# A change to a kernel

A Trainium2 kernel in raw Bass. Each change is traced through the code before it is run; then its result is given, and at the end why.

## The inputs

From the reference program:

~~~python
kernel_name = 'mk_perceiver_d1_seqx_r4_1cd5a0'
~~~

The reference program's inputs, by name, type and shape:

~~~text
x: float32 [4, 64, 256]
ctx_512: float32 [4, 1024, 128]
L0_xattn_Wq: float32 [256, 1024]
L0_xattn_Wk: float32 [128, 1024]
L0_xattn_Wv: float32 [128, 1024]
L0_xattn_Wo: float32 [1024, 256]
L0_xattn_bo: float32 [256]
L0_attn_k: float32 [2048, 256]
L0_attn_v: float32 [2048, 256]
L0_ffn_router_w: float32 [8, 256]
L0_ffn_w1: float32 [8, 256, 1024]
L0_ffn_b1: float32 [8, 1024]
L0_ffn_w2: float32 [8, 1024, 256]
L0_ffn_b2: float32 [8, 256]
~~~

## The kernel

This version passes the check below. Parts that the changes do not touch are left out, as marked.

~~~python
from contextlib import ExitStack
import concourse.bass as bass
# ... lines 3 to 14 stand in the diff
    INNER = wq.shape[1]
    HD = 64
    H = INNER // HD
    NBANK = bank_k.shape[0]
    E, _, HID = w1.shape
    CAP = int(SEQ * 2.0 / E) + 1
    TOK = B * SEQ
    NJ = TOK // P
    DC = D // P
    KC = KEYS // P
    MC = INNER // P
    NB = NBANK // P
    HC = HID // P
    TPB = H * SEQ // P
    TILES = B * TPB
    GT = 4
    GROUPS = TILES // GT
    SLOTS = 2 * CAP
    AS = NJ * SLOTS
    RING = 4
    with ExitStack() as stack:
        def sb(name, shape, dt=F32):
            return stack.enter_context(nc.sbuf_tensor(name, shape, dt))
        def sem(name):
            return stack.enter_context(nc.semaphore(name))
# ... lines 40 to 60 stand in the diff
        v_sb = sb("v_sb", [P, NB, D])
        ident = sb("ident", [P, P])
        rw_sb = sb("rw_sb", [E, D])
        rwT = sb("rwT", [P, DC, E])
        b1_sb = sb("b1_sb", [E * HC, P])
        b1T = sb("b1T", [P, E * HC])
        earlier = sb("earlier", [P, P])
        later = sb("later", [P, P])
        slot_no = sb("slot_no", [P, NJ, AS])
# ... lines 70 to 75 left out
        nmax = sb("nmax", [P, TILES])
        den = sb("den", [P, TILES])
        rden = sb("rden", [P, TILES])
# ... lines 79 to 82 left out
        lexp = sb("lexp", [P, NJ, E])
        lsum = sb("lsum", [P, NJ])
        lrec = sb("lrec", [P, NJ])
        prob = sb("prob", [P, NJ, E])
        rank_ge = sb("rank_ge", [P, NJ, E])
        rank_gt = sb("rank_gt", [P, NJ, E])
# ... lines 89 to 105 stand in the diff
        at = 0
        def carve(n):
            nonlocal at
# ... lines 109 to 115 stand in the diff
        h_in = region_t[:, 1024:1024 + 2 * HC * AS].rearrange("p (n m s) -> p n m s", n=2, m=HC)
        h_act = region_t[:, 4096:4096 + 2 * HC * AS].rearrange("p (n m s) -> p n m s", n=2, m=HC)
        fin = region_t[:, 6144:6144 + NJ * D].rearrange("p (j d) -> p j d", j=NJ)
        ps = stack.enter_context(nc.psum_tensor("ps", [P, 2, 4 * BANK], F32))
        def bank(r, n, width=BANK):
            return ps[:, r, n * BANK:n * BANK + width]
        def score_ps(g):
            return ps[:, 0, (g % 2) * KEYS:(g % 2 + 1) * KEYS]
        TURN0, TURN1, PV, MISC = range(4)
        x_in, wk_in, wq_in, wv_in, wo_in, bo_in = (sem(f"{n}_in") for n in ("x", "wk", "wq", "wv", "wo", "bo"))
        ctx_ld = [sem(f"ctx{b}_in") for b in range(B)]
        rw_in, b1_in, b2_in, k_in, v_in = (sem(f"{n}_in") for n in ("rw", "b1", "b2", "k", "v"))
        w1_in = [sem(f"w1_slot{n}_in") for n in range(RING)]
        w2_in = [sem(f"w2_slot{n}_in") for n in range(RING)]
# ... lines 130 to 134 left out
        rstd_ok = sem("rstd_ok")
        normed = sem("normed")
# ... lines 137 to 142 stand in the diff
        scored = sem("scored")
        maxed = sem("maxed")
# ... lines 145 to 147 left out
        misc_act = sem("misc_act")
# ... lines 149 to 152 left out
        x1T_ps = sem("x1T_ps")
        x1T_ok = sem("x1T_ok")
        vp_ps = sem("vp_ps")
# ... lines 156 to 173 left out
        gather_act = sem("gather_act")
        hid_ps = sem("hid_ps")
        hid_in = sem("hid_in")
# ... lines 177 to 181 left out
        y_ok = sem("y_ok")
        mixed = sem("mixed")
# ... lines 184 to 190 stand in the diff
        pair_at, pairs = {}, 0
        for g in range(STEPS):
            if g >= 2:
                pair_at["p", g - 2] = pairs
                pairs += 1
# ... lines 196 to 201 stand in the diff
            return even(kind, n) + 1
        MISC_ORDER = [("r", 0), ("r", 1), ("r", 2), ("r", 3), ("r", 4), ("v", 0), ("v", 1), ("r", 5), ("r", 6), ("r", 7)]
        misc_no = {key: n for n, key in enumerate(MISC_ORDER)}
        block = stack.enter_context(nc.Block())
        @block.sync
        def _(sp):
            def expert(e):
                n = e % RING
                if e < RING:
                    if n == 1:
                        sp.wait_ge(turned, odd("k", 3) + 1)
                    if n == 2:
                        sp.wait_ge(pv_ps, GROUPS)
                    if n == 3:
# ... lines 216 to 238 stand in the diff
            sp.dma_start(b2_bc, b2.rearrange("(a e) d -> a e d", a=1).to_broadcast([AS, E, D])).then_inc(b2_in, 16)
            expert(2)
            for e in range(RING, E):
                expert(e)
            out_v = out.rearrange("(j b) s d -> j (b s) d", j=NJ)
            for j in range(NJ):
                sp.wait_ge(fin_ok, j + 1)
                sp.dma_start(out_v[j], fin[:, j]).then_inc(out_done, 16)
            sp.wait_ge(out_done, 16 * NJ)
        @block.gpsimd
        def _(pool):
# ... lines 250 to 255 left out
            def power():
                pool.tensor_tensor(rstd[:, lo:hi], vare[:, lo:hi], mhalf[:, 0:1].to_broadcast([P, hi - lo]),
                                   ALU.pow).then_inc(rstd_ok, 1)
            link(pool.memset(mhalf[:, :], -0.5))
            link(pool.memset(ident[:, :], 0.0))
            pool.affine_select(out=ident[:, :], in_=ident[:, :], compare_op=ALU.not_equal, fill=1.0,
                               base=0, pattern=[[-1, P]], channel_multiplier=1).then_inc(consts, 1)
# ... lines 263 to 268 stand in the diff
                pool.tensor_tensor(x1[:, j], x_sb[:, j], bo_bc[:, :], ALU.add).then_inc(resid, 1)
            for m, sign, rows, cols in ((earlier, 1, slice(64, P), slice(0, 64)), (later, -1, slice(0, 64), slice(64, P))):
# ... lines 271 to 276 left out
            for j in range(NJ):
                for n in range(2):
# ... lines 279 to 284 stand in the diff
                n += 1
                if kind == "ln":
                    pool.wait_ge(var_ok, n)
                    power()
                else:
                    pool.wait_ge(var_ok, n)
                    pool.tensor_tensor(rnorm[:, lo:hi], msq[:, lo:hi], mhalf[:, 0:1], ALU.pow).then_inc(rstd_ok, 1)
        @block.tensor
# ... lines 293 to 299 stand in the diff
                    mm = pe.transpose(dst, src, idn)
                mm.then_inc(turned, 1)
            def turn_pair(u, sources):
                for half in range(2):
                    turn(u + half, [(bank(1, half)[:, n * P:(n + 1) * P], src, ident[:, :])
# ... lines 305 to 360 stand in the diff
                turn_pair(even("p", g), [[probs[:, g % 3, c * P:(c + 1) * P] for c in range(4 * half, 4 * half + 4)]
                                         for half in range(2)])
            def spread_recip(k):
                pe.wait_ge(recip, k + 1)
                n = misc_no["r", k]
                if n:
                    pe.wait_ge(misc_act, n)
                if k == 5:
                    pe.wait_ge(x1_ok, 1)
                if k == 6:
                    pe.wait_ge(x1T_ok, 1)
                for q in range(GT):
                    g = GT * k + q
                    mm = pe.transpose(bank(1, MISC)[:, q * P:(q + 1) * P], rden[:, g:g + 1].to_broadcast([P, P]), ident[:, :])
                mm.then_inc(misc_ps, 1)
# ... lines 376 to 387 stand in the diff
                if j == 0 and half == 0:
                    pe.wait_ge(wv_in, 16)
                if half == 0:
                    pe.wait_ge(attended, 4 * j + 4)
                if j == 0:
                    dst = bank(1, MISC)
                    pe.wait_ge(misc_act, misc_no["v", half])
# ... lines 395 to 407 stand in the diff
                if j == 0:
                    pe.wait_ge(misc_act, misc_no["v", 1] + 1)
                else:
                    pe.wait_ge(vp_out, 2)
                    pe.wait_ge(misc_act, len(MISC_ORDER))
                for m in range(MC):
                    mm = pe.matmul(bank(1, MISC)[:, 0:D], aT[:, m, :], wo_sb[:, m, :], start=(m == 0), stop=(m == MC - 1))
                mm.then_inc(wo_ps, 1)
            def turn_x1(j):
                pe.wait_ge(normed, NJ + j + 1)
                dst = bank(1, MISC)
                if j:
                    pe.wait_ge(x1_ok, 2)
                for c in range(DC):
                    mm = pe.transpose(dst[:, c * P:(c + 1) * P], xn[:, j, c * P:(c + 1) * P], ident[:, :])
                mm.then_inc(x1T_ps, 1)
# ... lines 424 to 439 stand in the diff
                for u in range(4):
                    for n in range(4):
                        i = 4 * u + n
                        mm = pe.transpose(bank(j, u)[:, n * P:(n + 1) * P], act_bank[:, j, i * P:(i + 1) * P], ident[:, :])
                    mm.then_inc(actT_ps, 1)
            def bank_values(j):
# ... lines 446 to 448 left out
                for i in range(NB):
                    mm = pe.matmul(bank(j, 0)[:, 0:D], actT[:, j, i, :], v_sb[:, i, :], start=(i == 0), stop=(i == NB - 1))
                mm.then_inc(bank_out, 1)
            def turn_x2(j):
                pe.wait_ge(normed, 2 * NJ + j + 1)
                for c in range(DC):
                    mm = pe.transpose(bank(j, 1)[:, c * P:(c + 1) * P], xn[:, j, c * P:(c + 1) * P], ident[:, :])
                mm.then_inc(x2T_ps, 1)
            def router(j):
                pe.wait_ge(x2T_ok, j + 1)
                for c in range(DC):
                    mm = pe.matmul(bank(j, 1)[:, D:D + E], xT[:, c, j * P:(j + 1) * P], rwT[:, c, :],
                                   start=(c == 0), stop=(c == DC - 1))
                mm.then_inc(logit_ps, 1)
            def spread_prob(j):
                pe.wait_ge(prob_ok, j + 1)
                for e in range(E):
                    mm = pe.transpose(bank(j, 2 + e // 4)[:, (e % 4) * P:(e % 4 + 1) * P],
                                      prob[:, j, e:e + 1].to_broadcast([P, P]), ident[:, :])
                mm.then_inc(spread_ps, 1)
            def gather(j):
                pe.wait_ge(own_ok, j + 1)
                for c in range(DC):
                    mm = pe.matmul(bank(j, c)[:, 0:E * SLOTS], xn[:, j, c * P:(c + 1) * P], own[:, j],
# ... lines 473 to 489 stand in the diff
                pe.wait_ge(gated_ok, e + 1)
                if e:
                    pe.wait_ge(gatedT_ok, e)
                for j in range(NJ):
                    mm = pe.transpose(bank(1, 0)[0:AS, j * P:(j + 1) * P], gated[:, e % 2, j, :], ident[:, :])
                mm.then_inc(gatedT_ps, 1)
            def expert_down(e):
                n = e % RING
                pe.wait_ge(w2_in[n], 16 * (e // RING + 1))
# ... lines 499 to 501 left out
                for m in range(HC):
                    mm = pe.matmul(bank(1, 1)[0:AS, 0:D], h_act[:, e % 2, m, :], w2_sb[n][:, m, :],
                                   start=(m == 0), stop=(m == HC - 1))
                mm.then_inc(y_ps, 1)
            def mix(e):
                pe.wait_ge(y_ok, e + 1)
                pe.wait_ge(gatedT_ok, e + 1)
                for j in range(NJ):
                    mm = pe.matmul(bank(1, 2 + j)[:, 0:D], gatedT[:, e % 2, j * P:(j + 1) * P], y_sb[:, e % 2, :],
                                   start=(e == 0), stop=(e == E - 1))
                mm.then_inc(mixed, 1)
            for g in range(STEPS):
                if g >= 2:
                    turn_probs(g - 2)
                if g in extras:
                    kind, n = extras[g]
# ... lines 518 to 537 left out
                if g == 29:
                    pe.wait_ge(misc_act, misc_no["r", 5] + 1)
# ... lines 540 to 563 left out
            for e in range(E):
                if e + 1 < E:
# ... lines 566 to 568 left out
                if e + 1 < E:
                    turn_gated(e + 1)
                expert_down(e)
# ... lines 572 to 610 stand in the diff
                        act.wait_ge(turned, odd("p", g - 3) + 1)
                    act.activation(probs[:, g % 3, :], score_ps(g), ACT.Exp, bias=nmax[:, g:g + 1],
                                   accum_out=den[:, g:g + 1]).then_inc(exped, 1)
                if g >= 6 and (g - 6) % GT == 0:
                    recip_copy((g - 6) // GT)
# ... lines 616 to 623 stand in the diff
                    act.wait_ge(pv_ps, GROUPS)
                act.activation(act_bank[:, j, :], ps[:, j, :], ACT.Square, accum_out=ssq[:, j:j + 1]).then_inc(squared, 1)
            def bank_gelu(j):
                act.wait_ge(squared, j + 1)
                act.wait_ge(rstd_ok, (3, 6)[j])
                act.activation(act_bank[:, j, :], ps[:, j, :], ACT.Gelu, scale=rnorm[:, j:j + 1]).then_inc(gelued, 1)
            def bank_turned(j):
                for u in range(2):
                    act.wait_ge(actT_ps, 4 * j + u + 1)
                    act.copy(actT[:, j, 4 * u:4 * u + 4, :], bank(j, u)).then_inc(actT_act, 1)
            def x2_turned(j):
                act.wait_ge(x2T_ps, j + 1)
                act.copy(xT[:, :, j * P:(j + 1) * P], bank(j, 1, D)).then_inc(x2T_ok, 1)
            def router_exp(j):
                act.wait_ge(lmax_ok, j + 1)
                act.activation(lexp[:, j, :], bank(j, 1)[:, D:D + E], ACT.Exp, bias=lmax[:, j:j + 1],
                               accum_out=lsum[:, j:j + 1]).then_inc(lexp_ok, 1)
# ... lines 641 to 657 stand in the diff
            bank_turned(1)
            router_exp(0)
            x2_turned(1)
            router_exp(1)
# ... lines 662 to 667 stand in the diff
                act.copy(gatedT[:, e % 2, :], bank(1, 0)[0:AS, 0:TOK]).then_inc(gatedT_ok, 1)
                for half in range(2):
                    act.wait_ge(hid_in, 2 * e + half + 1)
                    if e >= 2:
                        act.wait_ge(y_ps, e - 1)
                    act.activation(h_act[:, e % 2, 4 * half:4 * half + 4, :], h_in[:, e % 2, 4 * half:4 * half + 4, :],
                                   ACT.Gelu).then_inc(hid_ok, 1)
        @block.vector
        def _(dve):
            steps = 0
            def link(ins):
                nonlocal steps
# ... lines 680 to 688 stand in the diff
                for j in js:
                    link(dve.bn_stats(bn6[:, j, :], src[:, j, :]))
# ... lines 691 to 693 left out
                dve.tensor_scalar(vare[:, js[0]:js[-1] + 1], mv[:, js[0]:js[-1] + 1, 1], EPS, None,
                                  ALU.add).then_inc(var_ok, 1)
                return variances
            def normalise(src, js, n):
                dve.wait_ge(rstd_ok, n)
                for j in js:
                    dve.tensor_scalar(xn[:, j, :], src[:, j, :], mv[:, j, 0:1], rstd[:, j:j + 1], ALU.subtract,
# ... lines 701 to 720 stand in the diff
                b, tq = divmod(k, 2)
# ... lines 722 to 727 stand in the diff
                dve.tensor_tensor(x1[:, j, :], bank(1, MISC)[:, 0:D], x1[:, j, :], ALU.add).then_inc(x1_ok, 1)
                dve.wait_ge(x1_ok, j + 1)
            def mean_square(j):
# ... lines 731 to 733 left out
                dve.tensor_scalar(msq[:, j:j + 1], ssq[:, j:j + 1], 1.0 / NBANK, None, ALU.mult).then_inc(var_ok, 1)
# ... lines 735 to 738 left out
            def residual2(j):
                dve.wait_ge(bank_out, j + 1)
                dve.tensor_tensor(x2[:, j, :], bank(j, 0)[:, 0:D], x1[:, j, :], ALU.add).then_inc(x2_ok, 1)
                dve.wait_ge(x2_ok, j + 1)
            def router_max(j):
                dve.wait_ge(logit_ps, j + 1)
                dve.tensor_reduce(lmax[:, j:j + 1], bank(j, 1)[:, D:D + E], AX.X, ALU.max, negate=True).then_inc(lmax_ok, 1)
            def router_prob(j):
                dve.wait_ge(lexp_ok, j + 1)
                link(dve.reciprocal(lrec[:, j:j + 1], lsum[:, j:j + 1]))
                dve.tensor_scalar(prob[:, j, :], lexp[:, j, :], lrec[:, j:j + 1], None, ALU.mult).then_inc(prob_ok, 1)
            def ranks(j):
                dve.wait_ge(spread_ps, j + 1)
                for e in range(E):
                    src = bank(j, 2 + e // 4)[:, (e % 4) * P:(e % 4 + 1) * P]
                    dve.scalar_tensor_tensor(out=compared[:, 0, e, :], in0=src, scalar=prob[:, j, e:e + 1], in1=earlier[:, :],
                                             op0=ALU.is_ge, op1=ALU.mult, accum_out=rank_ge[:, j, e:e + 1])
                    last = dve.scalar_tensor_tensor(out=compared[:, 1, e, :], in0=src, scalar=prob[:, j, e:e + 1],
                                                    in1=later[:, :], op0=ALU.is_gt, op1=ALU.mult,
                                                    accum_out=rank_gt[:, j, e:e + 1])
                link(last)
                link(dve.tensor_tensor(rank[:, j, :], rank_ge[:, j, :], rank_gt[:, j, :], ALU.add))
                dve.tensor_tensor(own[:, j], slot_no[:, j:j + 1, j * SLOTS:(j + 1) * SLOTS].to_broadcast([P, E, SLOTS]),
                                  rank[:, j, :].rearrange("p (e a) -> p e a", a=1).to_broadcast([P, E, SLOTS]),
                                  ALU.is_equal).then_inc(own_ok, 1)
            for g in range(STEPS):
                if g >= 10 and (g - 10) % GT == 0:
                    scale_attended((g - 10) // GT)
                if g >= 2:
# ... lines 768 to 780 stand in the diff
                if g >= 5 and (g - 5) % GT == 0:
                    k = (g - 5) // GT
                    dve.wait_ge(exped, GT * k + GT)
                    dve.reciprocal(rden[:, GT * k:GT * k + GT], den[:, GT * k:GT * k + GT]).then_inc(recip, 1)
                if g == 25:
                    residual1(0)
# ... lines 787 to 800 stand in the diff
            bank_turned(1)
# ... lines 802 to 804 left out
            normalise(x2, [1], variance(x2, [1]))
# ... lines 806 to 811 stand in the diff
                for j in range(NJ):
                    last = dve.tensor_scalar(gated[:, e % 2, j, :], slot_no[:, j, :], rank[:, j, e:e + 1],
                                             prob[:, j, e:e + 1], ALU.is_equal, ALU.mult)
                last.then_inc(gated_ok, 1)
            def add_b1(e):
                for half in range(2):
                    dve.wait_ge(hid_ps, 2 * e + half + 1)
# ... lines 819 to 834 stand in the diff
                    dve.wait_ge(mixed, e - 1)
                dve.tensor_tensor(y_sb[:, e % 2, :], bank(1, 1)[0:AS, 0:D], b2_bc[:, e, :], ALU.add).then_inc(y_ok, 1)
            dve.wait_ge(mixed, E)
            for j in range(NJ):
                dve.tensor_tensor(fin[:, j, :], bank(1, 2 + j)[:, 0:D], x2[:, j, :], ALU.add).then_inc(fin_ok, 1)
# ... lines 840 to 842 left out
def kernel(**inputs):
# ... lines 844 to 849 left out
    for name in _INS:
        a = _np.ascontiguousarray(inputs[name])
        arrays[f"in_{name}_dram"] = a
        args.append(nc.dram_tensor(f"in_{name}_dram", a.shape, _mybir.dt.from_np(a.dtype), kind="ExternalInput").ap())
# ... lines 854 to 860 left out
~~~

## The check

Each version is built for the chip and then run in the instruction-level simulator with its race detector on. The run must end, and the outputs must be finite and agree with the reference within bounds. A version can fail by a data race, a semaphore race, a deadlock, NaN or inf, wrong values, a read of memory that it has not written, or a refusal by the build. The simulator fills memory that was never written with NaN and refuses most reads of bytes that still belong to an earlier tile.

## Change 1, to the kernel above

~~~diff
--- before.py
+++ after.py
@@ -3,12 +3,16 @@
 from concourse import mybir
 F32 = mybir.dt.float32
 I32 = mybir.dt.int32
+F16 = mybir.dt.float16
 ALU = mybir.AluOpType
 ACT = mybir.ActivationFunctionType
 AX = mybir.AxisListType
 P = 128
 BANK = 512
 EPS = 1e-5
+PSCALE = 256.0
+WSCALE = 256.0
+PARTS = ((0, 0), (0, 1), (1, 0))
 def perceiver_kernel(nc, x, ctx_in, wq, wk, wv, wo, bo, bank_k, bank_v, router_w, w1, b1, w2, b2, out):
     B, SEQ, D = x.shape
     KEYS, CD = ctx_in.shape[1:]
@@ -40,21 +44,19 @@
         x_sb = sb("x_sb", [P, NJ, D])
         xn = sb("xn", [P, NJ, D])
         x1 = sb("x1", [P, NJ, D])
-        x2 = sb("x2", [P, NJ, D])
         xT = sb("xT", [P, DC, TOK])
         bo_bc = sb("bo_bc", [P, D])
         region_a = sb("region_a", [P, 4096])
         wk_sb = sb("wk_sb", [P, INNER])
-        wkT = sb("wkT", [P, MC, CD])
+        region_w = sb("region_w", [P, MC * CD])
+        ctx_in32 = sb("ctx_in32", [P, 2, KC, CD])
         wv_sb = sb("wv_sb", [P, INNER])
         wo_sb = sb("wo_sb", [P, MC, D])
         region_q = sb("region_q", [P, 4096])
         region_c = sb("region_c", [P, 4096])
-        ctxT = sb("ctxT", [P, 2, KEYS])
+        region_x = sb("region_x", [P, 2 * KEYS])
         region_p = sb("region_p", [P, 3 * KEYS])
         region_t = sb("region_t", [P, 8192])
-        rb = sb("rb", [P, BANK])
-        aT = sb("aT", [P, MC, P])
         region_0 = sb("region_0", [P, 4096])
         region_1 = sb("region_1", [P, 4096])
         region_k = sb("region_k", [P, 4096])
@@ -89,17 +91,26 @@
         rank = sb("rank", [P, NJ, E])
         wq_sb = region_a[:, 0:2048].rearrange("p (c n) -> p c n", c=DC)
         qhT = region_a[:, 2048:4096].rearrange("p (m t) -> p m t", m=MC)
-        compared = region_a[:, 0:2 * E * P].rearrange("p (n e t) -> p n e t", n=2, e=E)
+        compared = region_x[:, :].rearrange("p (n e t) -> p n e t", n=2, e=E)
         oT = region_a[:, :].rearrange("p (h t) -> p h t", h=H)
-        qt = region_q[:, :].rearrange("p (b h s) -> p b h s", b=B, h=H)
-        ctx_sb = region_c[:, :].rearrange("p (b c d) -> p b c d", b=B, c=KC)
+        x2 = x_sb
+        wkT = region_w[:, :].rearrange("p (m d) -> p m d", m=MC)
+        aT = region_w[:, :].rearrange("p (m t) -> p m t", m=MC)
+        rb = wk_sb[:, 0:BANK]
+        def halves(region, n=None):
+            return region.bitcast(F16).rearrange("p (w n) -> p w n", w=2)
+        qt = halves(region_q[:, :]).rearrange("p w (b h s) -> p w b h s", b=B, h=H)
+        ctx_sb = halves(region_c[:, :]).rearrange("p w (b c d) -> p w b c d", b=B, c=KC)
+        ctxT = halves(region_x[:, :]).rearrange("p w (n k) -> p w n k", n=2)
+        w1_split = halves(region_a[:, :]).rearrange("p w (n c h) -> p w n c h", n=2, c=DC)
         probs = region_p[:, :].rearrange("p (n k) -> p n k", n=3)
         b2_bc = region_p[0:AS, 0:E * D].rearrange("p (e d) -> p e d", e=E)
-        pT = region_t[:, :].rearrange("p (n c q) -> p n c q", n=2, c=KC)
+        pT = halves(region_t[:, :]).rearrange("p w (n c q) -> p w n c q", n=2, c=KC)
         act_bank = region_t[:, 0:4096].rearrange("p (j n) -> p j n", j=NJ)
         actT = region_t[:, 4096:8192].rearrange("p (j i t) -> p j i t", j=NJ, i=NB)
         k_sb = region_1[:, :].rearrange("p (i d) -> p i d", i=NB)
-        kT = region_k[:, :].rearrange("p (c n) -> p c n", c=DC)
+        kT = halves(region_k[:, :]).rearrange("p w (c n) -> p w c n", c=DC)
+        xT_split = halves(wk_sb[:, BANK:BANK + DC * TOK]).rearrange("p w (c t) -> p w c t", c=DC)
         rings = [region_0, region_1, region_c, region_q]
         w1_sb = [r[:, 0:2048].rearrange("p (c n) -> p c n", c=DC) for r in rings]
         w2_sb = [r[:, 2048:4096].rearrange("p (m d) -> p m d", m=HC) for r in rings]
@@ -109,7 +120,7 @@
             at += n
             return region_k[:, at - n:at]
         own = carve(NJ * E * SLOTS).rearrange("p (j e s) -> p j e s", j=NJ, e=E)
-        xgT = carve(DC * E * AS).rearrange("p (c e s) -> p c e s", c=DC, e=E)
+        xgT = halves(carve(DC * E * AS)).rearrange("p w (c e s) -> p w c e s", c=DC, e=E)
         gated = carve(2 * NJ * AS).rearrange("p (n j s) -> p n j s", n=2, j=NJ)
         gatedT = carve(2 * TOK)[0:AS, :].rearrange("p (n t) -> p n t", n=2)
         y_sb = region_t[0:AS, 0:2 * D].rearrange("p (n d) -> p n d", n=2)
@@ -137,6 +148,15 @@
         turned = sem("turned")
         turn_act = sem("turn_act")
         turn_dve = sem("turn_dve")
+        wkT_ps, wkT_ok = sem("wkT_ps"), sem("wkT_ok")
+        xT_ps, xT_ok = sem("xT_ps"), sem("xT_ok")
+        small_ps, small_ok = sem("small_ps"), sem("small_ok")
+        ctx_hi = sem("ctx_hi")
+        ctx_lo = sem("ctx_lo")
+        x1T_hi = sem("x1T_hi")
+        gather_dve = sem("gather_dve")
+        w1_hi = sem("w1_hi")
+        w1_lo = sem("w1_lo")
         q_ps = sem("q_ps")
         q_act = sem("q_act")
         q_dve = sem("q_dve")
@@ -184,7 +204,7 @@
         fin_ok = sem("fin_ok")
         dve_step = sem("dve_step")
         act_step = sem("act_step")
-        SETUP = 6
+        SETUP = 2
         extras = {TPB * b + 3: ("ctx", b + 1) for b in range(B - 1)}
         extras.update({TILES - 7 + q: ("k", q) for q in range(4)})
         STEPS = TILES + 2
@@ -196,6 +216,9 @@
             if g in extras:
                 pair_at[extras[g]] = pairs
                 pairs += 1
+        def place(h):
+            m, r = divmod(h, 2)
+            return 2 * (4 * (m // 4) + 2 * (m // 2 % 2) + r) + m % 2
         def even(kind, n):
             return SETUP + 2 * pair_at[kind, n]
         def odd(kind, n):
@@ -216,23 +239,28 @@
                         sp.wait_ge(scored, TILES)
                 else:
                     sp.wait_ge(y_ps, e - RING + 1)
+                if e >= RING:
+                    sp.wait_ge(w1_lo, 2 * (e - RING + 1))
                 sp.dma_start(w1_sb[n], w1[e].rearrange("(c p) n -> p c n", p=P)).then_inc(w1_in[n], 16)
                 sp.dma_start(w2_sb[n], w2[e].rearrange("(m p) d -> p m d", p=P)).then_inc(w2_in[n], 16)
             sp.dma_start(x_sb[:, :, :], x.rearrange("(j b) s d -> (b s) j d", j=NJ)).then_inc(x_in, 16)
             sp.dma_start(wk_sb[:, :], wk).then_inc(wk_in, 16)
             sp.dma_start(wq_sb, wq.rearrange("(c p) n -> p c n", p=P)).then_inc(wq_in, 16)
             ctx_v = ctx_in.rearrange("b (p c) d -> b p c d", c=KC)
-            sp.dma_start(ctx_sb[:, 0], ctx_v[0]).then_inc(ctx_ld[0], 16)
+            sp.dma_start(ctx_in32[:, 0], ctx_v[0]).then_inc(ctx_ld[0], 16)
             sp.dma_start(rw_sb[:, :], router_w).then_inc(rw_in, 16)
             sp.dma_start(b1_sb[:, :], b1.rearrange("e (m p) -> (e m) p", p=P)).then_inc(b1_in, 16)
             sp.dma_start(bo_bc[:, :], bo.rearrange("(a d) -> a d", a=1).to_broadcast([P, D])).then_inc(bo_in, 16)
-            for b in range(1, B):
-                sp.dma_start(ctx_sb[:, b], ctx_v[b]).then_inc(ctx_ld[b], 16)
+            sp.dma_start(ctx_in32[:, 1], ctx_v[1]).then_inc(ctx_ld[1], 16)
             sp.dma_start(wv_sb[:, :], wv).then_inc(wv_in, 16)
             sp.dma_start(wo_sb[:, :, :], wo.rearrange("(m p) d -> p m d", p=P)).then_inc(wo_in, 16)
             sp.dma_start(k_sb, bank_k.rearrange("(p i) d -> p i d", i=NB)).then_inc(k_in, 16)
             sp.dma_start(v_sb[:, :, :], bank_v.rearrange("(p i) d -> p i d", i=NB)).then_inc(v_in, 16)
             expert(0)
+            for b in range(2, B):
+                sp.wait_ge(ctx_lo, b - 1)
+                sp.wait_ge(turned, 2 if b == 2 else odd("ctx", b - 2) + 1)
+                sp.dma_start(ctx_in32[:, b % 2], ctx_v[b]).then_inc(ctx_ld[b], 16)
             expert(1)
             expert(3)
             sp.wait_ge(turned, odd("p", TILES - 1) + 1)
@@ -263,6 +291,10 @@
             lo, hi = 0, NJ
             pool.wait_ge(var_ok, 1)
             power()
+            def context_lo(b):
+                pool.wait_ge(ctx_hi, b + 1)
+                pool.tensor_tensor(ctx_sb[:, 1, b], ctx_in32[:, b % 2], ctx_sb[:, 0, b], ALU.subtract).then_inc(ctx_lo, 1)
+            context_lo(0)
             pool.wait_ge(bo_in, 16)
             pool.wait_ge(x_in, 16)
             for j in range(NJ):
@@ -279,6 +311,8 @@
                     at_ = j * SLOTS + n * CAP
                     link(pool.tensor_copy(slot_no[64 * n:64 * n + 64, j, at_:at_ + CAP], count17[64 * n:64 * n + 64, :]))
             pool.sem_inc(consts, 1)
+            for b in range(1, B):
+                context_lo(b)
             n = 1
             for j, kind in ((0, "ln"), (0, "bank"), (1, "ln"), (0, "ln"), (1, "bank"), (1, "ln")):
                 lo, hi = j, j + 1
@@ -293,7 +327,7 @@
         def _(pe):
             def free_unit(u):
                 if u >= 2:
-                    pe.wait_ge((turn_act, turn_dve)[u % 2], u // 2)
+                    pe.wait_ge(turn_dve, u - 1)
             def turn(u, blocks):
                 free_unit(u)
                 for dst, src, idn in blocks:
@@ -305,56 +339,60 @@
                                     for n, src in enumerate(sources[half])])
             def turn_ctx(b, u):
                 pe.wait_ge(ctx_ld[b], 16)
-                turn_pair(u, [[ctx_sb[:, b, c] for c in range(4 * half, 4 * half + 4)] for half in range(2)])
+                turn_pair(u, [[ctx_in32[:, b % 2, c] for c in range(4 * half, 4 * half + 4)] for half in range(2)])
             pe.wait_ge(consts, 1)
             pe.wait_ge(wk_in, 16)
-            turn_pair(0, [[wk_sb[:, m * P:(m + 1) * P] for m in range(4 * half, 4 * half + 4)] for half in range(2)])
+            for m in range(MC):
+                mm = pe.transpose(bank(1, 2 + m // 4)[:, (m % 4) * P:(m % 4 + 1) * P], wk_sb[:, m * P:(m + 1) * P], ident[:, :])
+                if m % 4 == 3:
+                    mm.then_inc(wkT_ps, 1)
+            turn_ctx(0, 0)
             pe.wait_ge(normed, NJ)
-            turn(2, [(bank(1, 0)[:, (c * NJ + j) * P:(c * NJ + j + 1) * P], xn[:, j, c * P:(c + 1) * P], ident[:, :])
-                     for c in range(DC) for j in range(NJ)])
+            for c in range(DC):
+                for j in range(NJ):
+                    mm = pe.transpose(bank(0, 0)[:, (c * NJ + j) * P:(c * NJ + j + 1) * P], xn[:, j, c * P:(c + 1) * P],
+                                      ident[:, :])
+            mm.then_inc(xT_ps, 1)
             pe.wait_ge(rw_in, 16)
             pe.wait_ge(b1_in, 16)
-            turn(3, [(bank(1, 1)[:, c * E:(c + 1) * E], rw_sb[:, c * P:(c + 1) * P], ident[0:E, 0:E]) for c in range(DC)]
-                 + [(bank(1, 1)[:, 64:64 + E * HC], b1_sb[:, :], ident[0:E * HC, 0:E * HC])])
-            turn_ctx(0, 4)
+            for c in range(DC):
+                pe.transpose(bank(0, 3)[:, c * E:(c + 1) * E], rw_sb[:, c * P:(c + 1) * P], ident[0:E, 0:E])
+            pe.transpose(bank(0, 3)[:, 64:64 + E * HC], b1_sb[:, :], ident[0:E * HC, 0:E * HC]).then_inc(small_ps, 1)
             pe.wait_ge(wq_in, 16)
-            pe.wait_ge(turn_act, 2)
+            pe.wait_ge(xT_ok, 1)
             for m in range(MC):
+                if m == 6:
+                    pe.wait_ge(small_ok, 1)
                 for c in range(DC):
                     mm = pe.matmul(bank(0, m // 2)[:, (m % 2) * TOK:(m % 2 + 1) * TOK], wq_sb[:, c, m * P:(m + 1) * P],
                                    xT[:, c, :], start=(c == 0), stop=(c == DC - 1))
                 if m % 2:
                     mm.then_inc(q_ps, 1)
-            pe.wait_ge(turn_dve, 1)
+            pe.wait_ge(wkT_ok, 2)
+            pe.wait_ge(q_act, 2)
+            pe.wait_ge(q_dve, 2)
             for m in range(MC):
-                if m < 4:
-                    pe.wait_ge(q_act, 2)
-                    pe.wait_ge(q_dve, 2)
-                elif m % 2 == 0:
-                    if m == 4:
-                        pe.wait_ge(q_act, 4)
-                    else:
-                        pe.wait_ge(q_dve, 4)
+                if m in (4, 6):
+                    pe.wait_ge(q_dve, m)
                 for r in range(2):
                     b_ = 2 * (m // 2 % 2) + r
-                    mm = pe.matmul(bank(0, b_)[:, (m % 2) * TOK:(m % 2 + 1) * TOK], wkT[64 * r:64 * r + 64, m, :],
+                    mm = pe.matmul(bank(0, b_).rearrange("p (b q s) -> p b q s", b=B, q=2)[:, :, m % 2, :], wkT[64 * r:64 * r + 64, m, :],
                                    qhT[64 * r:64 * r + 64, m, :], start=True, stop=True)
                     if m % 2:
                         mm.then_inc(q_ps, 1)
             def scores(g):
                 b, t = divmod(g, TPB)
                 if g == 0:
-                    pe.wait_ge(q_act, 6)
-                    pe.wait_ge(q_dve, 6)
+                    pe.wait_ge(q_dve, 10)
                 if t == 0:
-                    u = 4 if b == 0 else even("ctx", b)
-                    pe.wait_ge(turn_act, u // 2 + 1)
-                    pe.wait_ge(turn_dve, u // 2 + 1)
+                    pe.wait_ge(turn_dve, 2 if b == 0 else odd("ctx", b) + 1)
                 if g >= 2:
                     pe.wait_ge(exped, g - 1)
-                for half in range(2):
-                    mm = pe.matmul(score_ps(g)[:, half * BANK:(half + 1) * BANK], qt[:, b, 2 * t:2 * t + 2, :],
-                                   ctxT[:, b % 2, half * BANK:(half + 1) * BANK], start=True, stop=True)
+                for qw, cw in PARTS:
+                    for half in range(2):
+                        mm = pe.matmul(score_ps(g)[:, half * BANK:(half + 1) * BANK], qt[:, qw, b, 2 * t:2 * t + 2, :],
+                                       ctxT[:, cw, b % 2, half * BANK:(half + 1) * BANK], start=(qw + cw == 0),
+                                       stop=(qw == 1))
                 mm.then_inc(scored, 1)
             def turn_probs(g):
                 pe.wait_ge(exped, g + 1)
@@ -376,12 +414,15 @@
             def attend(k, c):
                 b = k * GT // TPB
                 if c == 0:
-                    u = even("p", GT * k + GT - 1)
-                    pe.wait_ge(turn_act, u // 2 + 1)
-                    pe.wait_ge(turn_dve, u // 2 + 1)
+                    pe.wait_ge(turn_dve, odd("p", GT * k + GT - 1) + 1)
+                    pe.wait_ge(ctx_lo, b + 1)
+                    if k == 0:
+                        pe.wait_ge(wkT_ok, 2)
                     if k:
                         pe.wait_ge(attended, k)
-                mm = pe.matmul(bank(1, PV), ctx_sb[:, b, c], pT[:, k % 2, c, :], start=(c == 0), stop=(c == KC - 1))
+                for cw, pw in PARTS:
+                    mm = pe.matmul(bank(1, PV), ctx_sb[:, cw, b, c], pT[:, pw, k % 2, c, :],
+                                   start=(c == 0 and cw + pw == 0), stop=(c == KC - 1 and cw == 1))
                 if c == KC - 1:
                     mm.then_inc(pv_ps, 1)
             def values(j, half):
@@ -395,13 +436,12 @@
                 else:
                     dst = bank(1, half)
                     if half == 0:
-                        pe.wait_ge(turn_act, odd("p", TILES - 1) // 2 + 1)
-                        pe.wait_ge(turn_dve, odd("p", TILES - 1) // 2 + 1)
+                        pe.wait_ge(turn_dve, odd("p", TILES - 1) + 1)
                 for m in range(4 * half, 4 * half + 4):
                     for r in range(2):
                         h = 2 * m + r
                         mm = pe.matmul(dst[64 * r:64 * r + 64, (m % 4) * P:(m % 4 + 1) * P], wv_sb[:, h * HD:(h + 1) * HD],
-                                       oT[:, h, j * P:(j + 1) * P], start=True, stop=True)
+                                       oT[:, place(h), j * P:(j + 1) * P], start=True, stop=True)
                 mm.then_inc(misc_ps if j == 0 else vp_ps, 1)
             def project(j):
                 pe.wait_ge(wo_in, 16)
@@ -424,16 +464,17 @@
             def bank_scores(j):
                 pe.wait_ge(x1T_ok, j + 1)
                 if j == 0:
-                    pe.wait_ge(turn_act, even("k", 3) // 2 + 1)
-                    pe.wait_ge(turn_dve, even("k", 3) // 2 + 1)
+                    pe.wait_ge(turn_dve, odd("k", 3) + 1)
                     pe.wait_ge(exped, TILES)
                 else:
                     pe.wait_ge(attended, GROUPS)
                     pe.wait_ge(vp_out, 2)
-                for n in range(4):
-                    for c in range(DC):
-                        mm = pe.matmul(bank(j, n), xT[:, c, j * P:(j + 1) * P], kT[:, c, n * BANK:(n + 1) * BANK],
-                                       start=(c == 0), stop=(c == DC - 1))
+                for c in range(DC):
+                    for xw, kw in PARTS:
+                        for n in range(4):
+                            mm = pe.matmul(bank(j, n), xT_split[:, xw, c, j * P:(j + 1) * P],
+                                           kT[:, kw, c, n * BANK:(n + 1) * BANK],
+                                           start=(c == 0 and xw + kw == 0), stop=(c == DC - 1 and xw == 1))
                 mm.then_inc(bank_ps, 1)
             def turn_bank(j):
                 pe.wait_ge(gelued, j + 1)
@@ -473,17 +514,17 @@
                                    start=True, stop=True)
                     mm.then_inc(gather_ps, 1)
             def expert_up(e):
-                n = e % RING
-                pe.wait_ge(w1_in[n], 16 * (e // RING + 1))
+                pe.wait_ge(w1_lo, 2 * (e + 1))
                 if e == 0:
-                    pe.wait_ge(gather_act, NJ * DC)
+                    pe.wait_ge(gather_dve, NJ * DC)
                 if e >= 2:
                     pe.wait_ge(hid_in, 2 * (e - 1))
                 for m in range(HC):
                     for c in range(DC):
-                        mm = pe.matmul(bank(0, 2 * (e % 2) + m // 4)[:, (m % 4) * AS:(m % 4 + 1) * AS],
-                                       w1_sb[n][:, c, m * P:(m + 1) * P], xgT[:, c, e, :],
-                                       start=(c == 0), stop=(c == DC - 1))
+                        for ww, xw in PARTS:
+                            mm = pe.matmul(bank(0, 2 * (e % 2) + m // 4)[:, (m % 4) * AS:(m % 4 + 1) * AS],
+                                           w1_split[:, ww, e % 2, c, m * P:(m + 1) * P], xgT[:, xw, c, e, :],
+                                           start=(c == 0 and ww + xw == 0), stop=(c == DC - 1 and ww == 1))
                     if m % 4 == 3:
                         mm.then_inc(hid_ps, 1)
             def turn_gated(e):
@@ -572,39 +613,59 @@
             mix(E - 1)
         @block.scalar
         def _(act):
-            def copy_turned(u, dst, width=BANK):
+            def copy_turned(u, dst, scale=None):
                 act.wait_ge(turned, u + 1)
-                act.copy(dst, bank(1, 0, width)).then_inc(turn_act, 1)
-            copy_turned(0, wkT[:, 0:4, :])
-            copy_turned(2, xT[:, :, :])
-            copy_turned(4, ctxT[:, 0, 0:BANK])
+                if scale:
+                    act.mul(dst, bank(1, u % 2), scale).then_inc(turn_act, 1)
+                else:
+                    act.copy(dst, bank(1, u % 2)).then_inc(turn_act, 1)
+            def context_hi(b):
+                act.wait_ge(ctx_ld[b], 16)
+                act.copy(ctx_sb[:, 0, b], ctx_in32[:, b % 2]).then_inc(ctx_hi, 1)
+            act.wait_ge(wkT_ps, 1)
+            act.copy(wkT[:, 0:4, :], bank(1, 2)).then_inc(wkT_ok, 1)
+            act.wait_ge(xT_ps, 1)
+            act.copy(xT[:, :, :], bank(0, 0)).then_inc(xT_ok, 1)
+            for half in range(2):
+                copy_turned(half, ctxT[:, 0, 0, half * BANK:(half + 1) * BANK])
             for n in range(2):
                 act.wait_ge(q_ps, n + 1)
                 act.copy(qhT[:, 2 * n:2 * n + 2, :], bank(0, n)).then_inc(q_act, 1)
-            for n in range(2):
-                for r in range(2):
-                    act.wait_ge(q_ps, 4 + 4 * n + r + 1)
-                    act.mul(qt[:, :, 8 * n + r:8 * n + r + 3:2, :],
-                            bank(0, r).rearrange("p (h b s) -> p b h s", h=2, b=B), HD ** -0.5).then_inc(q_act, 1)
-            def misc_copy(key, dst, src=None):
+            for n in range(8):
+                act.wait_ge(q_ps, 4 + n + 1)
+                act.mul(qt[:, 0, :, 2 * n:2 * n + 2, :], bank(0, n % 4).rearrange("p (b q s) -> p b q s", b=B, q=2),
+                        HD ** -0.5).then_inc(q_act, 1)
+            context_hi(0)
+            def misc_copy(key, dst):
                 act.wait_ge(misc_ps, misc_no[key] + 1)
-                act.copy(dst, bank(1, MISC)).then_inc(misc_act, 1)
+                if key[0] == "r":
+                    act.mul(dst, bank(1, MISC), 1.0 / PSCALE).then_inc(misc_act, 1)
+                else:
+                    act.copy(dst, bank(1, MISC)).then_inc(misc_act, 1)
+            def x1_turned(j):
+                act.wait_ge(x1T_ps, j + 1)
+                act.copy(xT_split[:, 0, :, j * P:(j + 1) * P], bank(1, MISC, D)).then_inc(x1T_hi, 1)
             def recip_copy(k):
                 if k:
                     act.wait_ge(attended, k)
-                misc_copy(("r", k), rb[:, :])
+                misc_copy(("r", k), rb)
             for g in range(STEPS):
                 if g >= 2:
                     q = g - 2
                     if q % GT == 0 and q // GT >= 2:
                         act.wait_ge(pv_ps, q // GT - 1)
-                    copy_turned(even("p", q), pT[:, q // GT % 2, 0:4, (q % GT) * P:(q % GT + 1) * P])
+                    for half in range(2):
+                        copy_turned(even("p", q) + half,
+                                    pT[:, 0, q // GT % 2, 4 * half:4 * half + 4, (q % GT) * P:(q % GT + 1) * P], PSCALE)
                 if g in extras:
                     kind, n = extras[g]
+                    for half in range(2):
+                        if kind == "ctx":
+                            copy_turned(even("ctx", n) + half, ctxT[:, 0, n % 2, half * BANK:(half + 1) * BANK])
+                        else:
+                            copy_turned(even("k", n) + half, kT[:, 0, half, n * BANK:(n + 1) * BANK])
                     if kind == "ctx":
-                        copy_turned(even("ctx", n), ctxT[:, n % 2, 0:BANK])
-                    else:
-                        copy_turned(even("k", n), kT[:, 0, n * BANK:(n + 1) * BANK])
+                        context_hi(n)
                 if g < TILES:
                     act.wait_ge(maxed, g + 1)
                     if g >= 3:
@@ -616,8 +677,7 @@
                 if g in (23, 24):
                     misc_copy(("v", g - 23), aT[:, 4 * (g - 23):4 * (g - 23) + 4, :])
                 if g == 29:
-                    act.wait_ge(x1T_ps, 1)
-                    act.copy(xT[:, :, 0:P], bank(1, MISC, D)).then_inc(x1T_ok, 1)
+                    x1_turned(0)
             def bank_norm(j):
                 act.wait_ge(bank_ps, j + 1)
                 if j == 0:
@@ -641,17 +701,25 @@
             def gathered(j):
                 for c in range(DC):
                     act.wait_ge(gather_ps, DC * j + c + 1)
-                    act.copy(xgT[:, c, :, j * SLOTS:(j + 1) * SLOTS],
+                    act.copy(xgT[:, 0, c, :, j * SLOTS:(j + 1) * SLOTS],
                              bank(j, c)[:, 0:E * SLOTS].rearrange("p (e s) -> p e s", e=E)).then_inc(gather_act, 1)
+            def first_hi(e):
+                act.wait_ge(w1_in[e % RING], 16 * (e // RING + 1))
+                if e >= 2:
+                    act.wait_ge(hid_ps, 2 * (e - 1))
+                else:
+                    act.wait_ge(vp_ps, 2)
+                for c in range(DC):
+                    act.mul(w1_split[:, 0, e % 2, c], w1_sb[e % RING][:, c], WSCALE).then_inc(w1_hi, 1)
             recip_copy(GROUPS - 1)
             bank_norm(0)
             for half in range(2):
                 act.wait_ge(vp_ps, half + 1)
                 act.copy(aT[:, 4 * half:4 * half + 4, :], bank(1, half)).then_inc(vp_out, 1)
             bank_gelu(0)
+            first_hi(0)
             bank_turned(0)
-            act.wait_ge(x1T_ps, 2)
-            act.copy(xT[:, :, P:2 * P], bank(1, MISC, D)).then_inc(x1T_ok, 1)
+            x1_turned(1)
             x2_turned(0)
             bank_norm(1)
             bank_gelu(1)
@@ -662,6 +730,8 @@
             gathered(0)
             gathered(1)
             for e in range(E):
+                if e + 1 < E:
+                    first_hi(e + 1)
                 act.wait_ge(gatedT_ps, e + 1)
                 if e >= 2:
                     act.wait_ge(mixed, e - 1)
@@ -680,9 +750,14 @@
                 steps += 1
                 ins.then_inc(dve_step, 1)
                 dve.wait_ge(dve_step, steps)
-            def copy_turned(u, dst, width=BANK):
-                dve.wait_ge(turned, u + 1)
-                dve.tensor_copy(dst, bank(1, 1, width)).then_inc(turn_dve, 1)
+            def lo_part(dst, hi, src, scale=None):
+                if scale:
+                    return dve.scalar_tensor_tensor(out=dst, in0=src, scalar=scale, in1=hi, op0=ALU.mult,
+                                                    op1=ALU.subtract)
+                return dve.tensor_tensor(dst, src, hi, ALU.subtract)
+            def lo_turned(u, split, scale=None):
+                dve.wait_ge(turn_act, u + 1)
+                lo_part(split(1), split(0), bank(1, u % 2), scale).then_inc(turn_dve, 1)
             variances = 0
             def variance(src, js):
                 nonlocal variances
@@ -701,20 +776,21 @@
                                       ALU.mult).then_inc(normed, 1)
             dve.wait_ge(x_in, 16)
             normalise(x_sb, range(NJ), variance(x_sb, range(NJ)))
-            copy_turned(1, wkT[:, 4:8, :])
-            dve.wait_ge(turned, 4)
-            dve.tensor_copy(rwT[:, :, :], bank(1, 1, DC * E))
-            dve.tensor_copy(b1T[:, :], bank(1, 1)[:, 64:64 + E * HC]).then_inc(turn_dve, 1)
-            copy_turned(5, ctxT[:, 0, BANK:2 * BANK])
+            dve.wait_ge(wkT_ps, 2)
+            dve.tensor_copy(wkT[:, 4:8, :], bank(1, 3)).then_inc(wkT_ok, 1)
+            for half in range(2):
+                lo_turned(half, lambda w: ctxT[:, w, 0, half * BANK:(half + 1) * BANK])
+            dve.wait_ge(small_ps, 1)
+            dve.tensor_copy(rwT[:, :, :], bank(0, 3, DC * E))
+            dve.tensor_copy(b1T[:, :], bank(0, 3)[:, 64:64 + E * HC]).then_inc(small_ok, 1)
             for n in range(2, 4):
                 dve.wait_ge(q_ps, n + 1)
                 dve.tensor_copy(qhT[:, 2 * n:2 * n + 2, :], bank(0, n)).then_inc(q_dve, 1)
-            for n in range(2):
-                for r in range(2):
-                    dve.wait_ge(q_ps, 4 + 4 * n + 2 + r + 1)
-                    dve.tensor_scalar(qt[:, :, 8 * n + 4 + r:8 * n + 4 + r + 3:2, :],
-                                      bank(0, 2 + r).rearrange("p (h b s) -> p b h s", h=2, b=B), HD ** -0.5, None,
-                                      ALU.mult).then_inc(q_dve, 1)
+            for n in range(8):
+                dve.wait_ge(q_act, 2 + n + 1)
+                lo_part(qt[:, 1, :, 2 * n:2 * n + 2, :].rearrange("p b q s -> p b (q s)"),
+                        qt[:, 0, :, 2 * n:2 * n + 2, :].rearrange("p b q s -> p b (q s)"),
+                        bank(0, n % 4).rearrange("p (b t) -> p b t", b=B), HD ** -0.5).then_inc(q_dve, 1)
             def scale_attended(k):
                 dve.wait_ge(pv_ps, k + 1)
                 dve.wait_ge(misc_act, misc_no["r", k] + 1)
@@ -722,6 +798,20 @@
                 dve.tensor_tensor(oT[:, 8 * tq:8 * tq + 8, b * SEQ:(b + 1) * SEQ],
                                   bank(1, PV).rearrange("p (h s) -> p h s", s=SEQ),
                                   rb[:, :].rearrange("p (h s) -> p h s", s=SEQ), ALU.mult).then_inc(attended, 1)
+            def x1_lo(j):
+                dve.wait_ge(x1T_hi, j + 1)
+                lo_part(xT_split[:, 1, :, j * P:(j + 1) * P], xT_split[:, 0, :, j * P:(j + 1) * P],
+                        bank(1, MISC, D).rearrange("p (c t) -> p c t", c=DC)).then_inc(x1T_ok, 1)
+            def first_lo(e):
+                for c in range(DC):
+                    dve.wait_ge(w1_hi, DC * e + c + 1)
+                    lo_part(w1_split[:, 1, e % 2, c], w1_split[:, 0, e % 2, c], w1_sb[e % RING][:, c],
+                            WSCALE).then_inc(w1_lo, 1)
+            def gathered(j):
+                for c in range(DC):
+                    dve.wait_ge(gather_act, DC * j + c + 1)
+                    lo_part(xgT[:, 1, c, :, j * SLOTS:(j + 1) * SLOTS], xgT[:, 0, c, :, j * SLOTS:(j + 1) * SLOTS],
+                            bank(j, c)[:, 0:E * SLOTS].rearrange("p (e s) -> p e s", e=E)).then_inc(gather_dve, 1)
             def residual1(j):
                 dve.wait_ge(wo_ps, j + 1)
                 dve.wait_ge(resid, NJ)
@@ -768,13 +858,16 @@
                     q = g - 2
                     if q % GT == 0 and q // GT >= 2:
                         dve.wait_ge(pv_ps, q // GT - 1)
-                    copy_turned(odd("p", q), pT[:, q // GT % 2, 4:8, (q % GT) * P:(q % GT + 1) * P])
+                    for half in range(2):
+                        lo_turned(even("p", q) + half, lambda w: pT[:, w, q // GT % 2, 4 * half:4 * half + 4,
+                                                                   (q % GT) * P:(q % GT + 1) * P], PSCALE)
                 if g in extras:
                     kind, n = extras[g]
-                    if kind == "ctx":
-                        copy_turned(odd("ctx", n), ctxT[:, n % 2, BANK:2 * BANK])
-                    else:
-                        copy_turned(odd("k", n), kT[:, 1, n * BANK:(n + 1) * BANK])
+                    for half in range(2):
+                        if kind == "ctx":
+                            lo_turned(even("ctx", n) + half, lambda w: ctxT[:, w, n % 2, half * BANK:(half + 1) * BANK])
+                        else:
+                            lo_turned(even("k", n) + half, lambda w: kT[:, w, half, n * BANK:(n + 1) * BANK])
                 if g < TILES:
                     dve.wait_ge(scored, g + 1)
                     dve.tensor_reduce(nmax[:, g:g + 1], score_ps(g), AX.X, ALU.max, negate=True).then_inc(maxed, 1)
@@ -787,14 +880,17 @@
                     ln2 = variance(x1, [0])
                 if g == 26:
                     normalise(x1, [0], ln2)
+                if g == 29:
+                    x1_lo(0)
             scale_attended(GROUPS - 2) if (STEPS - 1 - 10) // GT < GROUPS - 2 else None
             mean_square(0)
             scale_attended(GROUPS - 1)
             bank_turned(0)
             residual1(1)
             normalise(x1, [1], variance(x1, [1]))
+            first_lo(0)
+            x1_lo(1)
             residual2(0)
-            dve.wait_ge(x1T_ps, 1)
             normalise(x2, [0], variance(x2, [0]))
             mean_square(1)
             router_max(0)
@@ -806,6 +902,8 @@
             router_max(1)
             router_prob(1)
             ranks(1)
+            gathered(0)
+            gathered(1)
             def gate(e):
                 if e >= 2:
                     dve.wait_ge(gatedT_ps, e - 1)
@@ -819,16 +917,19 @@
                     if e >= 2:
                         dve.wait_ge(hid_ok, 2 * (e - 2) + half + 1)
                     at_ = e * HC + 4 * half
-                    dve.tensor_tensor(h_in[:, e % 2, 4 * half:4 * half + 4, :],
-                                      bank(0, 2 * (e % 2) + half)[:, 0:4 * AS].rearrange("p (m s) -> p m s", m=4),
-                                      b1T[:, at_:at_ + 4].rearrange("p (m a) -> p m a", a=1).to_broadcast([P, 4, AS]),
-                                      ALU.add).then_inc(hid_in, 1)
+                    dve.scalar_tensor_tensor(
+                        out=h_in[:, e % 2, 4 * half:4 * half + 4, :],
+                        in0=bank(0, 2 * (e % 2) + half)[:, 0:4 * AS].rearrange("p (m s) -> p m s", m=4),
+                        scalar=1.0 / WSCALE, op0=ALU.mult, op1=ALU.add,
+                        in1=b1T[:, at_:at_ + 4].rearrange("p (m a) -> p m a", a=1).to_broadcast([P, 4, AS]),
+                    ).then_inc(hid_in, 1)
             gate(0)
             add_b1(0)
             dve.wait_ge(b2_in, 16)
             for e in range(E):
                 if e + 1 < E:
                     gate(e + 1)
+                    first_lo(e + 1)
                     add_b1(e + 1)
                 dve.wait_ge(y_ps, e + 1)
                 if e >= 2:
~~~

### Trace

1. The diff, in order.
- Constants: F16, PSCALE, WSCALE and PARTS are added.
- Buffers: x2, rb, aT and the wkT and ctxT tensors go; `region_w`, `ctx_in32` and `region_x` arrive.
- Views: qt, ctx_sb, ctxT, pT, kT, xgT, w1_split and xT_split become fp16 hi/lo pairs; x2 aliases x_sb, aT aliases wkT, rb and xT_split sit in wk_sb, compared sits in region_x.
- Semaphores: wkT_*, xT_*, small_*, ctx_hi/lo, x1T_hi, gather_dve, w1_hi/lo; SETUP is 2; `place(h)` is new.
- Sync: context loads use two slots; ring reload also waits on w1_lo.
- Pool: `context_lo`.
- Tensor: `free_unit`, setup banks, q projection, three-part products.
- Scalar writes the hi part, vector the lo part; `add_b1` rescales.

2. Shapes and space. The views give D=256, DC=2, KEYS=1024, NBANK=2048, B=4, SEQ=64, H=16, CD=128, E=8, CAP=17, SLOTS=34, AS=68, TILES=32, GROUPS=8. Removed: x2 512, rb 512 and aT 1024 floats, 2048 in all. Added: ctx_in32, 2·8·128=2048 floats. Net growth is 0 bytes.

3. Half views. qt: 8192 halves, two of 4·16·64=4096. ctx_sb: 4·8·128=4096. ctxT: 2·1024 per word. pT: 2·8·512=8192 per word. kT: 2·2048. w1_split: 2·2·1024=4096. xT_split: 2·256=512 per word in wk_sb floats 512 to 1023, clear of rb. The carve sum is 544+1088+272+512=2416, within 4096.

4. Aliases. aT over wkT: the key products on PE precede every misc_ps increment, and matmuls complete in order. rb and xT_split over wk_sb: the wk transposes precede as well. x2 over x_sb: the vector engine read x_sb first, Pool's reads close with `dve.wait_ge(resid, NJ)` in residual1, and residual2 comes later. compared over ctxT follows spread_ps, after all scores. w1_split over oT: `act.wait_ge(vp_ps, 2)` follows the last oT read.

5. Setup banks. wkT uses banks (1,2) and (1,3), context 0 uses (1,0) and (1,1), xT uses (0,0), the small transposes use (0,3). The q products wait xT_ok before bank 0 and small_ok at m=6, where `m // 2` is 3. Bank MISC is reused after `pe.wait_ge(wkT_ok, 2)`. No overlap.

6. Second q stage. q_ps is 4 after q. m=1 gives 5 and 6, m=3 gives 7 and 8, m=7 ends at 12. Scalar trip n waits 5+n and reads bank n%4: n=0 waits 5 (m=1, r=0), n=7 waits 12. Does m=4 overwrite banks 0 and 1 too soon? It waits q_dve 4, two qhT copies plus lo trips 0 and 1, and each lo follows its hi. m=6 waits 6. Scores wait 10 = 2+8. Different row tiles write different banks.

7. Head order. Head h=2m+r lies in trip n=4(m//4)+2(m//2%2)+r at q=m%2, position 2n+q; that is `place(h)`. Scores take positions 2t and 2t+1, oT stores by position, values read `oT[:, place(h)`. For h=5 (m=2, r=1), n=3 and the position is 6. Consistent.

8. Turn units. Unit u uses bank u%2; PE waits turn_dve u-1, which says unit u-2 is finished. Scalar reads on turned, vector reads on turn_act, so the two never share the bank in time. First reuse: u=2 waits 1. Both consumers take the probabilities, then the extra, as PE does. pT's reuse wait on pv_ps stands on both writers.

9. Context slots. Load b=2 waits ctx_lo 1 (Pool finished slot 0, and scalar before it through ctx_hi) and turned 2 (PE finished). b=3 waits ctx_lo 2 and the ctx-1 odd unit. Is there a cycle? context_lo(1) follows only Pool setup and ctx_hi 2, issued at g=3; the loads are wanted at g=11 and g=19. attend waits `ctx_lo, b + 1`. Pool's later power steps start at var_ok 2, from g=25.

10. Accumulation. Each score half owns a bank: start at (0,0), stop at qw=1. Bank scores use four banks; start at c=0, part (0,0). attend stays in PV over c. expert_up groups share a bank but each closes before the next opens, so clearing bits, as the Trainium skill's PSUM page describes, costs no open sum.

11. Scales. Probabilities are at most 1 after max subtraction, so 256 fits fp16. rb carries 1/256, restoring the ratio. w1 is scaled by 256 and add_b1 multiplies by 1/256 before the bias. The dropped lo·lo term is about 2^-22.

12. x1T and gather. PE fills MISC, scalar writes hi, vector reads MISC and increments x1T_ok; spread_recip k=6 waits x1T_ok 1. The removed `dve.wait_ge(x1T_ps, 1)` is implied by `x1_lo(0)`. For j=1, first_lo(0) waits on first_hi(0), which needs gelu inputs, w1_in[0] and vp_ps 2; none waits on the vector engine past that point. Gathers: expert_up(0) waits gather_dve 4; gate(0) stands behind gathered(1) on the in-order vector queue, which guards turn_gated's bank (1,0).

13. Expert loop. hi(e), e≥2, waits hid_ps 2(e-1), the end of up(e-2), which frees slot e%2. lo follows, and up(e) waits w1_lo 2(e+1). At e=4, the reload of region_0 waits w1_lo 2 and y_ps 1, both from expert 0; hi(4) is reached in scalar trip e=3, after gelu(2). At e=7 the same lag holds. No cycle.

14. Operands. lo_part has at most one PSUM input and an SBUF fp16 output; Pool's subtraction is SBUF only. One place is uneven: for probabilities `lo_turned` passes `bank(1, u % 2)` as [P,512] with hi and dst as [P,4,128], while x1_lo and gathered rearrange the bank. Will the instruction accept it? The element order and count (512) agree. The passing code mixes such shapes in copies, `act.copy(xT[:, :, 0:P], bank(1, MISC, D))`, and in matmul operands, but no printed two-input operation does. The Trainium skill describes operands as address, step and count only. This stays a builder risk, not a shown failure.

15. Weighing. Waits, banks and scales close. The riskiest new access is the vector lo read of a turn bank and its reuse, closed by `pe.wait_ge(turn_dve, u - 1)` with `dve.wait_ge(turn_act, u + 1)`. The residue is the mixed shape of step 14, which would be a build refusal. The forecast is a pass.

Verdict before the run: it passes the check (chance of passing: 74 in 100).

### Result

The version passed the check.

## Why change 1 passed

A near version deadlocked:

~~~text
DeadlockException: Deadlock detected!
simulate(): machine quiescent with 13 timeline(s) still parked — deadlock:
  Core 0: DVE waits for ACT, ACT waits for DVE.
  Core 0: DVE is stuck at I-2683 (TensorTensor, kernel.py:757): x1T_hi (Sem141) is 0 and must be >= 1. ACT I-2228 (TensorCopy, kernel.py:647) would add 1, but comes 2 instructions after I-2225, where ACT is stuck; 1 more instruction would add to it.
  Core 0: ACT is stuck at I-2225 (EventSemaphore, just before kernel.py:673): maxed (Sem149) is 29 and must be >= 30. DVE I-2685 (TensorReduce, kernel.py:875) would add 1, but comes 1 instruction after I-2683, where DVE is stuck; 2 more instructions would add to it.
[cut]
~~~

From that version to this one:

~~~diff
--- before.py
+++ after.py
@@ -869,6 +869,4 @@
                         else:
                             lo_turned(even("k", n) + half, lambda w: kT[:, w, half, n * BANK:(n + 1) * BANK])
-                if g == 29:
-                    x1_lo(0)
                 if g < TILES:
                     dve.wait_ge(scored, g + 1)
@@ -883,4 +881,6 @@
                 if g == 26:
                     normalise(x1, [0], ln2)
+                if g == 29:
+                    x1_lo(0)
             scale_attended(GROUPS - 2) if (STEPS - 1 - 10) // GT < GROUPS - 2 else None
             mean_square(0)
~~~

The tightest place is trip g=29 of the step loop, where the scalar and vector queues wait on each other. On the scalar queue, trip 29 waits `act.wait_ge(maxed, g + 1)`, which is 30, before its Exp, and reaches `x1_turned(0)` only afterwards. On the vector queue, `x1_lo(0)` waits `x1T_hi` 1, which only `x1_turned(0)` supplies.

In the passing version `if g == 29: x1_lo(0)` stands after the `tensor_reduce` that increments `maxed`. So maxed reaches 30, the scalar queue passes its Exp and `x1_turned(0)`, and the vector queue gets x1T_hi 1.

The near version puts `x1_lo(0)` before `dve.wait_ge(scored, g + 1)` and that reduce. Its message names both halves of the cycle: DVE stuck with x1T_hi 0 needing 1, ACT stuck with maxed 29 needing 30, and each missing increment placed behind the other queue's stuck instruction. The rule comes from code and message: each queue passes its waits in order, so an increment behind a blocked wait never comes.

On a chip. No chip run of this version is shown, and a pass in the simulator leaves that open.

The trace in hindsight. The forecast was right, but no step made the check that matters most. Step 12 traced MISC for j=0 as "PE fills MISC, scalar writes hi, vector reads MISC" without placing `x1_lo(0)` against `maxed` within trip 29; the queue order was examined for j=1 only.

Step 3's "2·2·1024=4096" for w1_split is right as n·c·h, with HID 1024. Step 9's "wanted at g=11 and g=19" is right for PE's extras.

Step 14 left the [P,512] against [P,4,128] operands to the builder; the pass settles that the build accepts them. Step 12's claim on gelu inputs and step 2's shapes rest partly on left-out lines.

To carry over. When a copy is split into a hi part on one in-order queue and a lo part on another, place each new wait against the increments that the other queue needs in the same loop trip.
